# A change to a kernel

A Trainium2 kernel in raw Bass. Each change is traced through the code before it is run; then its result is given, and at the end why.

## The inputs

From the reference program:

~~~python
kernel_name = 'mk_hybrid_d4_jaxref_r8_26cd5c'
~~~

The reference program's inputs, by name, type and shape:

~~~text
L0_attn_a_x: float32 [1, 1024, 256]
L0_attn_a_Wq: float32 [256, 256]
L0_attn_a_Wk: float32 [256, 256]
L0_attn_a_Wv: float32 [256, 256]
L0_attn_a_Wo: float32 [256, 256]
L0_attn_b_norm_scale: float32 [256]
L0_attn_b_split_scale: float32 [256]
L0_attn_b_Wq: float32 [256, 256]
L0_attn_b_Wk: float32 [128, 256]
L0_attn_b_Wv: float32 [128, 256]
L0_attn_b_Wo: float32 [256, 256]
L0_ffn_ln1_w: float32 [256]
L0_ffn_ln2_w: float32 [256]
L0_ffn_Wq: float32 [256, 256]
L0_ffn_Wk: float32 [256, 256]
L0_ffn_Wv: float32 [256, 256]
L0_ffn_Wo: float32 [256, 256]
L0_ffn_A: float32 [256, 16]
L0_ffn_B: float32 [16, 1024]
L0_ffn_W_in_base: float32 [1024, 256]
L0_ffn_W_up_base: float32 [1024, 256]
L0_ffn_W_down: float32 [256, 1024]
L1_attn_a_Wq: float32 [16, 256]
L1_attn_a_Wk: float32 [16, 256]
L1_attn_a_Wog: float32 [256, 256]
L1_attn_a_Wig: float32 [256, 256]
L1_attn_a_Wo: float32 [256, 256]
L1_attn_a_g_norm_w: float32 [256]
L1_attn_b_W: float32 [256, 256]
L1_attn_b_b: float32 [256]
L1_ffn_gate_weight: float32 [32, 256]
L1_ffn_gate_up_proj: float32 [32, 192, 256]
L1_ffn_down_proj: float32 [32, 256, 96]
L2_attn_a_W_Q: float32 [16, 128, 256]
L2_attn_a_W_K: float32 [16, 128, 256]
L2_attn_a_W_V: float32 [16, 128, 256]
L2_attn_a_W_O: float32 [16, 256, 128]
L2_attn_b_wq: float32 [2048, 256]
L2_attn_b_wk: float32 [2048, 256]
L2_attn_b_wv: float32 [2048, 256]
L2_attn_b_wo: float32 [256, 2048]
L2_attn_b_q_norm_w: float32 [128]
L2_attn_b_k_norm_w: float32 [128]
L2_attn_b_rope_cos: float32 [256, 64]
L2_attn_b_rope_sin: float32 [256, 64]
L2_ffn_gate_w: float32 [704, 256]
L2_ffn_up_w: float32 [704, 256]
L2_ffn_down_w: float32 [256, 704]
L2_ffn_gate_s: float32 [704]
L2_ffn_up_s: float32 [704]
L2_ffn_down_s: float32 [256]
L3_attn_a_Wq: float32 [16, 256, 16]
L3_attn_a_bq: float32 [16, 16]
L3_attn_a_Wk: float32 [16, 256, 16]
L3_attn_a_bk: float32 [16, 16]
L3_attn_a_Wv: float32 [16, 256, 16]
L3_attn_a_bv: float32 [16, 16]
L3_attn_a_Wo: float32 [256, 256]
L3_attn_a_bo: float32 [256]
L3_attn_b_W_xproj: float32 [160, 256]
L3_attn_b_W_dt: float32 [256, 128]
L3_attn_b_b_dt: float32 [256]
L3_attn_b_A: float32 [256, 16]
L3_attn_b_D: float32 [256]
L3_ffn_W_base: float32 [256, 256]
L3_ffn_b_base: float32 [256]
L3_ffn_A_s: float32 [256, 16]
L3_ffn_B_s: float32 [16, 256]
L3_ffn_A_r: float32 [6, 256, 16]
L3_ffn_B_r: float32 [6, 16, 256]
L3_ffn_W_router: float32 [256, 6]
L3_ffn_b_router: float32 [6]
~~~

## The kernel

This version passes the check below. Parts that the changes do not touch are left out, as marked.

~~~python
from contextlib import ExitStack
import concourse.bass as bass
import numpy as np
from concourse import mybir
ALU = mybir.AluOpType
ACT = mybir.ActivationFunctionType
AX = mybir.AxisListType.X
F32 = mybir.dt.float32
BF16 = mybir.dt.bfloat16
U32 = mybir.dt.uint32
P = 128
TOK = 1024
D = 256
NT = TOK // P
DC = D // P
HALF = 512
MASKED = -1.0e30
class Core:
    def __init__(self, nc, dram, whole):
        self.nc = nc
        self.dram = dram
        self.old = []
        self.count = 0
        def sb(name, shape, dt=F32):
            return whole.enter_context(nc.sbuf_tensor(name, shape, dt))
        self.x = sb("x", [P, NT, D])
        self.hT = sb("hT", [P, DC, TOK])
        self.ident = sb("ident", [P, P])
# ... lines 29 to 32 left out
class Stage:
    def __init__(self, core, name):
        self.core, self.nc, self.name = core, core.nc, f"{name}{core.count}"
# ... lines 36 to 38 left out
    def sem(self, name):
        s = self.nc.alloc_semaphore(f"{self.name}_{name}")
        self.sems.append(s)
        return s
    def sb(self, name, shape, dt=F32):
        return self.stack.enter_context(self.nc.sbuf_tensor(f"{self.name}_{name}", shape, dt))
    def psum(self, name, shape, dt=F32):
        return self.stack.enter_context(self.nc.psum_tensor(f"{self.name}_ps_{name}", shape, dt))
# ... lines 47 to 54 left out
        self.block = self.nc.Block(no_gpsimd_drain=True)
# ... lines 56 to 62 left out
        self.core.old = self.sems
# ... lines 64 to 74 left out
        loaded, zeroed, ones_set = st.sem("loaded"), st.sem("zeroed"), st.sem("ones_set")
        block = st.opened
        @block.sync
        def _(sp):
            for c in range(2):
                half = slice(c * NT // 2, (c + 1) * NT // 2)
                sp.dma_start(x[:, half, :], core.dram["x"].rearrange("(t p) d -> p t d", p=P)[:, half, :]
                             ).then_inc(loaded, 16)
            sp.wait_ge(loaded, 32)
# ... lines 84 to 103 left out
        block = st.opened
        @block.sync
        def _(sp):
            for c in range(2):
                half = slice(c * NT // 2, (c + 1) * NT // 2)
                sp.dma_start(out.rearrange("(t p) d -> p t d", p=P)[:, half, :], core.x[:, half, :]
                             ).then_inc(stored, 16)
            sp.wait_ge(stored, 32)
def early(core, stack, name, loads):
    tiles = [stack.enter_context(core.nc.sbuf_tensor(f"{name}{core.count}_early{n}", shape, F32))
             for n, (shape, _) in enumerate(loads)]
    return tiles, [(to, source) for to, (_, source) in zip(tiles, loads)]
def normalise(core, outs, second=None, keep=False, rows=None, loads=()):
    nc, x = core.nc, core.x
    with Stage(core, "norm") as st:
        block = st.opened
# ... lines 120 to 123 left out
        turned = [st.psum(f"turned{n}", [P, HALF]) for n in range(4)]
# ... lines 125 to 130 left out
        columns_in, loaded = st.sem("columns_in"), st.sem("loaded")
        @block.sync
        def _(sp):
            for n, c, w in columns:
                sp.dma_start(column_sb[n, c][:], core.dram[w]).then_inc(columns_in, 16)
            for to, source in loads:
                sp.dma_start(to[:], source).then_inc(loaded, 16)
            if loads:
                sp.wait_ge(loaded, 16 * len(loads))
        @block.gpsimd
        def _(pool):
            st.clear_old(pool)
            if keep:
                for t in range(NT):
                    pool.wait_ge(tile_done, t + 1)
                    nc.gpsimd.tensor_tensor(x[:, t, :], x[:, t, :], h[:, t, :], ALU.add
                                            ).then_inc(sums, 1)
        @block.vector
        def _(dve):
# ... lines 150 to 156 left out
            nc.vector.tensor_scalar(spread[:], mv[:, :, 1], 1e-5, None, ALU.add).then_inc(variance, 1)
# ... lines 158 to 162 left out
            if second:
                kind, eps = second
                dve.wait_ge(squared, NT)
                nc.vector.tensor_scalar(spread[:], square_sum[:], 1.0 / D, eps if kind == "rms" else 0.0,
                                        ALU.mult, ALU.add).then_inc(variance, 1)
# ... lines 168 to 176 left out
            for n, (dst, ws) in enumerate(outs):
                if ws:
                    dve.wait_ge(columns_in, 16 * len(columns))
                for half in range(2):
                    for c in range(DC):
# ... lines 182 to 184 left out
                        src = turned[2 * half + c][:]
                        to = dst[:, c, half * HALF:(half + 1) * HALF]
                        if not ws:
                            nc.vector.tensor_copy(to, src).then_inc(written_dve, 1)
# ... lines 189 to 191 left out
                        else:
                            nc.vector.tensor_scalar(to, src, column_sb[n, 0][:, c:c + 1],
# ... lines 194 to 196 left out
        def _(act):
            act.wait_ge(variance, 2 * NT + 1)
            nc.scalar.activation(spread[:], spread[:], ACT.Sqrt).then_inc(root, 1)
            if second:
                for t in range(NT):
# ... lines 202 to 204 left out
                    nc.scalar.activation(squares[:, t % 2, :], h[:, t, :], ACT.Square,
                                         accum_out=square_sum[:, t:t + 1]).then_inc(squared, 1)
                act.wait_ge(variance, 2 * NT + 2)
                nc.scalar.activation(spread[:], spread[:], ACT.Sqrt).then_inc(root, 1)
            for n, (dst, ws) in enumerate(outs):
                if ws:
                    act.wait_ge(columns_in, 16 * len(columns))
                for half in range(2):
                    for c in range(DC):
                        if half == 0 or len(ws) >= 2:
                            continue
                        act.wait_ge(turned_ready, 2 * half + c + 1)
                        src = turned[2 * half + c][:]
                        to = dst[:, c, half * HALF:(half + 1) * HALF]
                        if ws:
                            nc.scalar.mul(to, src, column_sb[n, 0][:, c:c + 1]).then_inc(written_act, 1)
                        else:
                            nc.scalar.copy(to, src).then_inc(written_act, 1)
        @block.tensor
        def _(pe):
            for half in range(2):
                for c in range(DC):
                    for i in range(4):
                        t = 4 * half + i
                        pe.wait_ge(tile_done, (NT if second else 0) + t + 1)
# ... lines 230 to 443 stand in the diff
SPLIT = HD * len(TERMS)
WITH_MAX = SPLIT + 3
UNITS = [(kt, half) for half in range(2) for kt in range(4 * half + 4)]
STACKED = 16 * 2 * len(TERMS)
PIECES = [(j, t, c) for j in range(4) for t in range(NT) for c in range(1 + t // 4)]
def narrow_loads(core, stack, name, bias=False):
    loads = [([P, DC, 3 * D], core.dram[f"{name}_wn"])]
    if bias:
        loads += [([P, 4], core.dram[f"{name}_bn"]), ([P, D], core.dram[f"{name}_v_bias"].broadcast_to([P, D]))]
    return early(core, stack, name, loads)
def narrow_attention(core, name, loaded, bias=False, out_bias=None, into=None):
    nc = core.nc
    with ExitStack() as layer:
        count = core.count
        def sb(part, shape, dt=F32):
            return layer.enter_context(nc.sbuf_tensor(f"{name}{count}_{part}", shape, dt))
        oT = sb("oT", [P, QUADS, TOK])
        with ExitStack() as inner:
            def inner_sb(part, shape, dt=F32):
                return inner.enter_context(nc.sbuf_tensor(f"{name}{count}_{part}", shape, dt))
# ... lines 464 to 466 left out
            project_and_split(core, name, loaded, parts_dram, qs, ks, v, bias)
            weigh_values(core, name, parts_dram, qs, ks, v, oT)
        project_heads(core, name, oT, out_bias, into)
def stack_parts(sp, qs, ks, parts_dram, i, signal):
    for to, n in ((qs, i // 2 * 2), (ks, i // 2 * 2 + 1)):
        rows = slice(i % 2 * 4 * HD, (i % 2 * 4 + 4) * HD)
        for s, term in enumerate(TERMS):
            sp.dma_start(to[s * HD:(s + 1) * HD, 4 * i:4 * i + 4, :],
                         parts_dram[n, term[n % 2], rows].rearrange("(h d) t -> d h t", h=4)
                         ).then_inc(signal, 16)
def project_and_split(core, name, loaded, parts_dram, qs, ks, v, bias):
    nc, hT = core.nc, core.hT
    with Stage(core, f"{name}p") as st:
        block = st.opened
# ... lines 481 to 487 left out
        projected, v_ready, filled, stacked = (st.sem("projected"), st.sem("v_ready"), st.sem("filled"),
# ... lines 489 to 491 left out
        def store_parts(engine, n, signal):
            for i, ready in enumerate((firsts, seconds, thirds)):
                engine.wait_ge(ready, n + 1)
                engine.dma_start(parts_dram[n, i], parts[n][i][:]).then_inc(signal, 16)
        @block.sync
        def _(sp):
            for n in range(2):
                store_parts(sp, n, stored)
            sp.wait_ge(stored, 16 * 6)
            stack_parts(sp, qs, ks, parts_dram, 0, stacked)
            sp.wait_ge(stacked, STACKED)
        @block.gpsimd
        def _(pool):
            nc.gpsimd.memset(v[:], 0.0).then_inc(filled, 1)
            pool.wait_ge(filled, 1)
            nc.gpsimd.memset(v[:, :, :, :, HD:HD + 1], 1.0).then_inc(filled, 1)
            pool.wait_ge(filled, 2)
            nc.gpsimd.memset(ks[SPLIT:WITH_MAX, :, :], 1.0).then_inc(ones_in, 1)
            st.clear_old(pool)
            pool.wait_ge(ones_in, 1)
        @block.tensor
        def _(pe):
            for n in range(4):
# ... lines 515 to 522 left out
                last.then_inc(projected, 1)
# ... lines 524 to 531 left out
        def _(act):
            for n in range(4):
                act.wait_ge(projected, n + 1)
# ... lines 535 to 537 left out
                else:
                    nc.scalar.copy(whole[n][:], ps[n % 2][:]).then_inc(wholes, 1)
                act.wait_ge(wholes, n + 1)
                nc.scalar.copy(parts[n][0][:], whole[n][:]).then_inc(firsts, 1)
# ... lines 542 to 570 left out
def weigh_values(core, name, parts_dram, qs, ks, v, oT):
# ... lines 572 to 574 left out
    FREE = 2
# ... lines 576 to 579 left out
    with Stage(core, f"{name}w") as st:
        block = st.opened
# ... lines 582 to 589 left out
        ps_scores = [st.psum(f"scores{n}", [P, 2, HALF]) for n in range(2)]
        ps_out = st.psum("out", [P, HALF])
        scored, peaked, combined = st.sem("scored"), st.sem("peaked"), st.sem("combined")
        parted, part_step, max_turned = st.sem("parted"), st.sem("part_step"), st.sem("max_turned")
        max_kept, max_in, stacked = st.sem("max_kept"), st.sem("max_in"), st.sem("stacked")
        rescored, exped, added = st.sem("rescored"), st.sem("exped"), st.sem("added")
# ... lines 596 to 714 left out
            def weigh(i, s):
                n = s // 2
                at = first_query(n)
                act.wait_ge(rescored, i * SLOTS + (s + 1))
                act.wait_ge(added, i * NU + (n + 1))
                nc.scalar.activation(weights[s % 4][:, :, at:], ps_scores[s % 2][:, :, at:], ACT.Exp,
                                     scale=HD ** -0.5).then_inc(exped, 1)
# ... lines 722 to 736 left out
            def find_max(i, n):
                j, t, c = PIECES[n]
                dve.wait_ge(scored, i * NP + (n + 1))
                width = min((t + 1) * P - c * HALF, HALF)
                nc.vector.tensor_reduce(piece_max[:, j, t, c:c + 1], ps_max[n % MAX_BANKS][:, 0:width], AX, ALU.max,
                                        negate=True).then_inc(peaked, 1)
# ... lines 743 to 779 left out
    lots = [(half, q) for half in range(2) for q in range(QUADS)]
    with Stage(core, f"{name}o") as st:
        block = st.opened
        wo = st.sb("wo", [P, QUADS, D])
# ... lines 784 to 789 left out
        wo_in, ready, biased = st.sem("wo_in"), st.sem("ready"), st.sem("biased")
        turned, inverted, spread, divided = st.sem("turned"), st.sem("inverted"), st.sem("spread"), st.sem("divided")
# ... lines 792 to 798 left out
        def _(sp):
            sp.dma_start(wo[:], core.dram[f"{name}_won"]).then_inc(wo_in, 16)
            if out_bias:
                sp.dma_start(o_bias[:], core.dram[out_bias].broadcast_to([P, D])).then_inc(wo_in, 16)
        @block.gpsimd
        def _(pool):
            st.clear_old(pool)
            if out_bias:
                pool.wait_ge(wo_in, 32)
                nc.gpsimd.tensor_tensor(x[:], x[:], o_bias[:].unsqueeze(1).broadcast_to([P, NT, D]), ALU.add
                                        ).then_inc(biased, 1)
# ... lines 810 to 834 left out
        def _(act):
            act.wait_ge(inverted, 1)
            widen(nc.scalar.copy, 1)
# ... lines 838 to 861 left out
    nc, x, hT = core.nc, core.x, core.hT
    scale = P ** -0.5 / softcap
    NU = len(UNITS)
    with ExitStack() as layer:
        rows = layer.enter_context(nc.sbuf_tensor(f"{name}_rows", [P, NT, heads * P], F32))
        wo = layer.enter_context(nc.sbuf_tensor(f"{name}_wo", [P, heads, D], F32))
# ... lines 868 to 875 left out
            turned, power = st.sb("turned", [P, 2 * NT]), st.sb("power", [P, 2 * NT])
# ... lines 877 to 880 left out
            keep = st.sb("keep", [P, P])
            turns, pair = st.sb("turns", [P, 4, heads]), st.sb("pair", [P, 2, heads])
# ... lines 883 to 887 left out
            wo_in, turns_in = st.sem("wo_in"), st.sem("turns_in")
            made, kept, filled = st.sem("made"), st.sem("kept"), st.sem("filled")
            squares_summed, meaned, inverted = st.sem("squares_summed"), st.sem("meaned"), st.sem("inverted")
            scored, capped, exped, masked = st.sem("scored"), st.sem("capped"), st.sem("exped"), st.sem("masked")
            summed, sum_inverted, scaled = st.sem("summed"), st.sem("sum_inverted"), st.sem("scaled")
# ... lines 893 to 1048 left out
                def weigh(h, u):
                    kt, half, at = span(u)
                    act.wait_ge(capped, h * NU + (u + 1 + THREE))
                    act.wait_ge(summed, h * NT + (TILES - 4 if u < 4 else TILES))
                    nc.scalar.activation(weights[u][:, at:], tanhs[u % 3][:, at:], ACT.Exp, scale=softcap
                                         ).then_inc(exped, 1)
# ... lines 1055 to 1125 left out
        block = st.opened
        turned = [st.sb(f"turned{n}", [P, HALF]) for n in range(3)]
        ps_turn = [st.psum(f"turn{n}", [P, HALF]) for n in range(3)]
        ps_y = [st.psum(f"y{n}", [P, HALF]) for n in range(2)]
        rows_turned, ready = st.sem("rows_turned"), st.sem("ready")
        kept = [st.sem("kept_dve"), st.sem("kept_act")]
        added = st.sem("added")
        lots = [(t, a) for t in range(NT) for a in range(0, chunks, 4)]
# ... lines 1134 to 1137 left out
        def _(pool):
            st.clear_old(pool)
# ... lines 1140 to 1165 left out
        def _(act):
            for n in range(1, NL, 2):
                copy_lot(act, nc.scalar.copy, n)
# ... lines 1169 to 1183 left out
    nc, hT = core.nc, core.hT
# ... lines 1185 to 1189 left out
        rows = layer.enter_context(nc.sbuf_tensor(f"{name}_rows", [P, NT, heads * P], F32))
        wo = layer.enter_context(nc.sbuf_tensor(f"{name}_wo", [P, heads, D], F32))
# ... lines 1192 to 1198 left out
            negmax, row_sum, inverse = st.sb("negmax", [P, NT]), st.sb("row_sum", [P, NT]), st.sb("inverse", [P, NT])
# ... lines 1200 to 1203 left out
            wo_in, made, kept = st.sem("wo_in"), st.sem("made"), st.sem("kept")
            scored, peaked, maxed, exped = st.sem("scored"), st.sem("peaked"), st.sem("maxed"), st.sem("exped")
            turned, first_kept, second_kept = st.sem("turned"), st.sem("first_kept"), st.sem("second_kept")
            summed, inverted, scaled = st.sem("summed"), st.sem("inverted"), st.sem("scaled")
# ... lines 1208 to 1217 left out
            def _(sp):
                for h in range(heads):
                    if h >= 2:
                        sp.wait_ge(made, (h - 1) * NM)
                    sp.dma_start(w[h % 2][:], core.dram[f"{name}_w"][h]).then_inc(w_in[h % 2], 16)
                sp.dma_start(wo[:], core.dram[f"{name}_wo"]).then_inc(wo_in, 16)
                sp.wait_ge(wo_in, 16)
            @block.gpsimd
            def _(pool):
                st.clear_old(pool)
# ... lines 1228 to 1315 left out
                def exp(h, i):
                    act.wait_ge(maxed, h * NT + (i + 1))
                    act.wait_ge(turned, h * NB + (banks(i - 2) + NB))
                    nc.scalar.activation(probs[i % 2][:, 0:width(i)], ps_scores[i % 2][:, 0:width(i)], ACT.Exp,
                                         bias=negmax[:, i:i + 1], scale=scale, accum_out=row_sum[:, i:i + 1]
                                         ).then_inc(exped, 1)
# ... lines 1322 to 1346 left out
                def find_max(h, i):
                    dve.wait_ge(scored, h * NT + (i + 1))
                    nc.vector.tensor_reduce(negmax[:, i:i + 1], ps_scores[i % 2][:, 0:width(i)], AX, ALU.max,
                                            negate=True).then_inc(peaked, 1)
                    dve.wait_ge(peaked, h * NT + (i + 1))
                    nc.vector.tensor_scalar(negmax[:, i:i + 1], negmax[:, i:i + 1], scale, None, ALU.mult
                                            ).then_inc(maxed, 1)
# ... lines 1354 to 1384 left out
def gated_feed_forward(core, name, tiles, body, source=None, scaled=False, low_rank=None, combine=None,
                       down_scale=None):
    nc, x = core.nc, core.x
    hT = source if source is not None else core.hT
    UNITS = 2 * body
    TURNS = tiles // body
    FREE = 4
# ... lines 1392 to 1395 left out
        block = st.opened
# ... lines 1397 to 1406 left out
        ps_out = [st.psum(f"out{n}", [P, HALF]) for n in range(4)]
        w_in = [st.sem(f"w_in{n}") for n in range(2)]
# ... lines 1409 to 1519 left out
        def sb(name, shape):
            return layer.enter_context(core.nc.sbuf_tensor(f"ff{count}_{name}", shape, F32))
# ... lines 1522 to 1524 left out
        loaded, loads = narrow_loads(core, layer, "L0f")
# ... lines 1526 to 1533 left out
        block = st.opened
# ... lines 1535 to 1537 left out
        ps_turn = [st.psum(f"turn{n}", [P, HALF]) for n in range(4)]
        ps_factor = [st.psum(f"factor{n}", [16, HALF]) for n in range(2)]
        ps_low = [st.psum(f"low{n}", [16, HALF]) for n in range(2)]
        a_in, turned, kept = st.sem("a_in"), st.sem("turned"), st.sem("kept")
        factored, tanhed = st.sem("factored"), st.sem("tanhed")
        @block.sync
        def _(sp):
            sp.dma_start(a[:], core.dram["L0f_A"]).then_inc(a_in, 16)
        @block.gpsimd
        def _(pool):
            st.clear_old(pool)
# ... lines 1549 to 1568 left out
        def _(act):
            for half in range(2):
                act.wait_ge(factored, half + 1)
                nc.scalar.activation(factor[:, half * HALF:(half + 1) * HALF], ps_factor[half][:], ACT.Tanh
                                     ).then_inc(tanhed, 1)
# ... lines 1574 to 1591 left out
        loaded, loads = early(core, stack, "experts", [
            ([P, DC, EXPERTS], core.dram["L1f_router"]),
            ([P, EXPERTS], core.dram["expert_number"].broadcast_to([P, EXPERTS]))])
        normalise(core, [(core.hT, [])], loads=loads)
# ... lines 1596 to 1599 left out
    nc, hT = core.nc, core.hT
    with Stage(core, "route") as st:
        block = st.opened
        logits, p = st.sb("logits", [P, NT, EXPERTS]), st.sb("p", [P, NT, EXPERTS])
        peak, total, inverse = st.sb("peak", [P, NT]), st.sb("total", [P, NT]), st.sb("inverse", [P, NT])
# ... lines 1605 to 1610 left out
        ps_turn = [st.psum(f"turn{n}", [EXPERTS, HALF]) for n in range(2)]
        step, projected, exped = st.sem("step"), st.sem("projected"), st.sem("exped")
        shifted, ready, turned = st.sem("shifted"), st.sem("ready"), st.sem("turned")
# ... lines 1614 to 1620 left out
        def _(sp):
            sp.wait_ge(copied, 2)
            sp.dma_start(combine, weightsT[:]).then_inc(stored, 16)
            sp.wait_ge(stored, 16)
        @block.gpsimd
        def _(pool):
            st.clear_old(pool)
# ... lines 1628 to 1641 left out
        def _(act):
            act.wait_ge(shifted, 1)
            nc.scalar.activation(p[:], logits[:], ACT.Exp).then_inc(exped, 1)
# ... lines 1645 to 1689 left out
    nc, x, hT = core.nc, core.x, core.hT
    with ExitStack() as layer:
        (w, bias), loads = early(core, layer, "decay", [([P, DC, D], core.dram["L1b_w"]),
                                                        ([P, DC], core.dram["L1b_b"])])
        normalise(core, [(core.hT, [])], loads=loads)
        st = layer.enter_context(Stage(core, "decay"))
        block = st.opened
# ... lines 1697 to 1699 left out
        projected, decays, feeds = st.sem("projected"), st.sem("decays"), st.sem("feeds")
        scanned, turned = st.sem("scanned"), st.sem("turned")
        @block.gpsimd
        def _(pool):
            st.clear_old(pool)
# ... lines 1705 to 1721 left out
        def _(act):
            for e in range(DC):
                for half in range(2):
                    act.wait_ge(projected, 2 * e + half + 1)
                    nc.scalar.activation(lam[:, e, half * HALF:(half + 1) * HALF], ps_lam[2 * e + half][:],
                                         ACT.Sigmoid, bias=bias[:, e:e + 1]).then_inc(decays, 1)
# ... lines 1728 to 1742 left out
    nc, x, hT = core.nc, core.x, core.hT
    LOW = RANK * (1 + ROUTES)
    with ExitStack() as layer:
        loaded, loads = early(core, layer, "low", [
            ([P, DC, LOW + ROUTES], core.dram["L3f_w1"]), ([P, DC, D], core.dram["L3f_base"]),
            ([LOW + 1, D], core.dram["L3f_w2"]),
            ([P, ROUTES], core.dram["L3f_router_bias"].broadcast_to([P, ROUTES])),
            ([P, ROUTES], core.dram["expert_number"][:, 0:ROUTES].broadcast_to([P, ROUTES]))])
        w1, base, w2, router_bias, number = loaded
        normalise(core, [(core.hT, [])], loads=loads)
        st = layer.enter_context(Stage(core, "low"))
# ... lines 1754 to 1770 left out
        def _(pool):
            nc.gpsimd.memset(zeros[:], 0.0).then_inc(zeroed, 1)
            nc.gpsimd.memset(p[:], -1.0).then_inc(filled, 1)
            nc.gpsimd.memset(z[:], 1.0).then_inc(filled, 1)
            st.clear_old(pool)
# ... lines 1776 to 1803 left out
        def _(act):
            act.wait_ge(shifted, 1)
            act.wait_ge(filled, 1)
            nc.scalar.activation(p[:, :, 0:ROUTES], shifted_logits[:], ACT.Exp).then_inc(exped, 1)
            act.wait_ge(turned, 2)
            nc.scalar.copy(zT[:, HALF:], ps_turn[1][:]).then_inc(kept_act, 1)
# ... lines 1810 to 1864 left out
def scan_states(core, wx, wdt, bias, a, skip, bc):
    nc, x, hT = core.nc, core.x, core.hT
    UNITS = 2 * STATES
# ... lines 1868 to 2015 left out
CHUNK = 64
KEYS = 16
def linear_attention(core):
    nc = core.nc
    with ExitStack() as layer:
        def sb(name, shape):
            return layer.enter_context(nc.sbuf_tensor(f"la_{name}", shape, F32))
# ... lines 2023 to 2053 left out
        def _(pool):
            st.clear_old(pool)
# ... lines 2056 to 2111 left out
def chunks(core, h, anchored_q, anchored_k, decayed_q, kept_k, chunk_decay, o):
    nc = core.nc
    NC = 2 * NT
    with Stage(core, "chunks") as st:
# ... lines 2116 to 2129 left out
        def _(sp):
            sp.dma_start(mask[:], core.dram["chunk_mask"]).then_inc(in_, 16)
        @block.gpsimd
        def _(pool):
            nc.gpsimd.memset(states[:, 0, :], 0.0).then_inc(zeroed, 1)
            st.clear_old(pool)
        @block.tensor
        def _(pe):
# ... lines 2138 to 2151 left out
            for c in range(NC):
                t, at = place(c)
# ... lines 2154 to 2163 left out
        def _(act):
            for n in range(4):
                act.wait_ge(o_ready, n + 1)
                nc.scalar.copy(o[:, 2 * n:2 * n + 2, :], ps_o[n % 2][:].rearrange("p (t d) -> p t d", t=2)
                               ).then_inc(o_kept, 1)
# ... lines 2169 to 2183 left out
def gate_and_project(core, o):
    nc, x, hT = core.nc, core.x, core.hT
    with Stage(core, "gate") as st:
# ... lines 2187 to 2193 left out
        ps_turn = [st.psum(f"turn{n}", [P, HALF]) for n in range(4)]
        ps_go = [st.psum(f"go{n}", [P, HALF]) for n in range(2)]
        ps_y = [st.psum(f"y{n}", [P, HALF]) for n in range(2)]
        in_, turned, kept, gone = st.sem("in"), st.sem("turned"), st.sem("kept"), st.sem("gone")
        squared, root, step, silued = st.sem("squared"), st.sem("root"), st.sem("step"), st.sem("silued")
        gated, r_turned, r_kept, y_ready = st.sem("gated"), st.sem("r_turned"), st.sem("r_kept"), st.sem("y_ready")
        y_added, mean_ready = st.sem("y_added"), st.sem("mean_ready")
        @block.sync
        def _(sp):
            sp.dma_start(w[:], core.dram["L1a_w"]).then_inc(in_, 16)
            sp.dma_start(norm_w[:], core.dram["L1a_norm"]).then_inc(in_, 16)
        @block.gpsimd
        def _(pool):
            st.clear_old(pool)
        @block.tensor
        def _(pe):
# ... lines 2210 to 2234 left out
            for t in range(NT):
                pe.wait_ge(r_kept, 2 if t < 4 else 4)
                if t % 2 == 0 and t >= 4:
                    pe.wait_ge(y_added, t // 2 - 1)
# ... lines 2239 to 2242 left out
                if t % 2:
                    last.then_inc(y_ready, 1)
        @block.scalar
        def _(act):
            for t in range(NT):
                if t >= 2:
                    act.wait_ge(squared, t - 1)
                nc.scalar.activation(squares[:, t % 2, :], o[:, t, :], ACT.Square,
                                     accum_out=square_sum[:, t:t + 1]).then_inc(squared, 1)
# ... lines 2252 to 2258 left out
        def _(dve):
# ... lines 2260 to 2265 left out
            nc.vector.tensor_scalar(square_sum[:], square_sum[:], 1.0 / D, 1e-5, ALU.mult, ALU.add
                                    ).then_inc(mean_ready, 1)
            dve.wait_ge(root, 1)
            link(nc.vector.reciprocal(inverse[:], square_sum[:]))
# ... lines 2270 to 2276 left out
            for n in range(4):
                dve.wait_ge(r_turned, n + 1)
                c = n % 2
                nc.vector.tensor_scalar(rT[:, c, n // 2 * HALF:(n // 2 + 1) * HALF], ps_turn[n][:],
                                        norm_w[:, c:c + 1], None, ALU.mult).then_inc(r_kept, 1)
            for n in range(4):
                dve.wait_ge(y_ready, n + 1)
                two = x[:, 2 * n:2 * n + 2, :]
                nc.vector.tensor_tensor(two, two, ps_y[n % 2][:].rearrange("p (t d) -> p t d", t=2), ALU.add
                                        ).then_inc(y_added, 1)
def build(nc, dram, out, first, last):
    with ExitStack() as whole:
        core = Core(nc, dram, whole)
        load_input(core)
        layers = [
            attention_layer_0a, feed_forward_0, attention_layer_0b, feed_forward_0,
            linear_attention, experts, decay_scan, experts,
            attention_layer_2a, ternary_feed_forward, attention_layer_2b, ternary_feed_forward,
            attention_layer_3a, low_rank_experts, state_space, low_rank_experts,
        ]
        for layer in layers[first:last]:
            layer(core)
        store_output(core, out)
def attention_layer_0a(core):
    with ExitStack() as layer:
        loaded, loads = narrow_loads(core, layer, "L0a")
# ... lines 2303 to 2310 stand in the diff
def attention_layer_2b(core):
    normalise(core, [(core.hT, [])])
    capped_attention(core, "L2b", 16, 50.0)
def attention_layer_3a(core):
    with ExitStack() as layer:
        loaded, loads = narrow_loads(core, layer, "L3a", bias=True)
        normalise(core, [(core.hT, [])], loads=loads)
        narrow_attention(core, "L3a", loaded, bias=True, out_bias="L3a_bo")
def rows_in_chunks(w):
    k, n = w.shape
    return np.ascontiguousarray(w.reshape(k // P, P, n).transpose(1, 0, 2))
def column_pairs(v):
    return np.ascontiguousarray(v.reshape(-1, P).T)
def spread_heads(w, group, heads, hd):
    to = np.zeros((w.shape[0], P), w.dtype)
    for j in range(heads):
        h = group * heads + j
        to[:, j * (P // heads):j * (P // heads) + hd] = w[:, h * hd:(h + 1) * hd]
    return to
def attention_weights(wq, wk, wv, groups, heads, hd, shared_kv):
    out = []
    for g in range(groups):
        q = spread_heads(wq, g, heads, hd)
        if shared_kv:
            k = np.concatenate([wk[:, g * hd:(g + 1) * hd]] * heads, 1)
            v = wv[:, g * hd:(g + 1) * hd]
        else:
            k = spread_heads(wk, g, heads, hd)
            v = wv[:, g * heads * hd:(g + 1) * heads * hd]
# ... lines 2340 to 2415 left out
def kernel(**inputs):
# ... lines 2417 to 2420 left out
    dram = {n: nc.dram_tensor(f"in_{n}", v.shape, mybir.dt.from_np(v.dtype), kind="ExternalInput").ap()
# ... lines 2422 to 2426 left out
~~~

## The check

Each version is built for the chip and then run in the instruction-level simulator with its race detector on. The run must end, and the outputs must be finite and agree with the reference within bounds. A version can fail by a data race, a semaphore race, a deadlock, NaN or inf, wrong values, a read of memory that it has not written, or a refusal by the build. The simulator fills memory that was never written with NaN and refuses most reads of bytes that still belong to an earlier tile.

## Change 1, to the kernel above

~~~diff
--- before.py
+++ after.py
@@ -230,214 +230,193 @@
                         last = nc.tensor.transpose(turned[2 * half + c][:, i * P:(i + 1) * P],
                                                    h[:, t, c * P:(c + 1) * P], core.ident[:])
                     last.then_inc(turned_ready, 1)
-def attention(core, name, groups, heads, hd, scale):
+def paired_attention(core, name, loaded):
     nc, x, hT = core.nc, core.x, core.hT
-    gw = heads * hd
-    stride = P // heads
-    total = groups * gw
-    NCH = total // P
-    items = [(j, t) for j in range(heads) for t in range(NT)]
+    GROUPS, HD2 = 2, 64
+    items = [(g, t) for g in range(GROUPS) for t in range(NT)]
     NI = len(items)
-    FREE = 1
+    w, wo = loaded
     with Stage(core, name) as st:
         block = st.opened
-        w = st.sb("w", [P, DC, 2 * P + hd])
-        wo = st.sb("wo", [P, NCH, D])
-        qT, kT = st.sb("qT", [P, TOK]), st.sb("kT", [P, TOK])
-        v = st.sb("v", [P, NT, hd])
-        probs = [st.sb(f"probs{n}", [P, TOK]) for n in range(2)]
-        probsT = [st.sb(f"probsT{n}", [P, TOK]) for n in range(2)]
-        negmax, rowsum, rowinv = st.sb("negmax", [P, NI]), st.sb("rowsum", [P, NI]), st.sb("rowinv", [P, NI])
-        rows = st.sb("rows", [P, NT, total])
-        ps_scores = [st.psum(f"scores{n}", [P, TOK]) for n in range(2)]
+        qT, kT = st.sb("qT", [P, GROUPS, TOK]), st.sb("kT", [P, GROUPS, TOK])
+        v = st.sb("v", [P, GROUPS, NT, HD2])
+        probs = [[st.sb(f"probs{n}_{j}", [P, TOK]) for j in range(2)] for n in range(2)]
+        probsT = [st.sb(f"probsT{n}", [P, 2, TOK]) for n in range(2)]
+        negmax, rowsum, rowinv = (st.sb("negmax", [P, 2 * NI]), st.sb("rowsum", [P, 2 * NI]),
+                                  st.sb("rowinv", [P, 2 * NI]))
+        outT = st.sb("outT", [P, GROUPS, TOK])
+        ps_scores = [st.psum(f"scores{j}", [P, TOK]) for j in range(2)]
         ps_turn = [st.psum(f"turn{n}", [P, HALF]) for n in range(2)]
-        ps_out = st.psum("out", [P, HALF])
-        w_in, wo_in, projected = st.sem("w_in"), st.sem("wo_in"), st.sem("projected")
-        v_kept, k_kept, q_kept = st.sem("v_kept"), st.sem("k_kept"), st.sem("q_kept")
-        scored, maxed, exped = st.sem("scored"), st.sem("maxed"), st.sem("exped")
-        turned, first_kept, second_kept = st.sem("turned"), st.sem("first_kept"), st.sem("second_kept")
-        summed, inverted, scaled = st.sem("summed"), st.sem("inverted"), st.sem("scaled")
-        rows_turned, rowsT_kept = st.sem("rows_turned"), st.sem("rowsT_kept")
-        out_ready, out_added = st.sem("out_ready"), st.sem("out_added")
-        peaked = st.sem("peaked")
-        @block.sync
-        def _(sp):
-            sp.dma_start(w[:], core.dram[f"{name}_w"][0]).then_inc(w_in, 16)
-            sp.dma_start(wo[:], core.dram[f"{name}_wo"]).then_inc(wo_in, 16)
-            with sp.Fori(1, groups) as g:
-                sp.wait_ge(projected, 3 * g)
-                sp.dma_start(w[:], core.dram[f"{name}_w"][bass.ds(g, 1)].rearrange("a p c n -> (a p) c n")
-                             ).then_inc(w_in, 16)
+        ps_out, ps_y = st.psum("out", [P, 4, P]), st.psum("y", [P, 2, D])
+        projected, q_kept, k_kept, v_kept = st.sem("projected"), st.sem("q_kept"), st.sem("k_kept"), st.sem("v_kept")
+        scored, maxed, exped, inverted = st.sem("scored"), st.sem("maxed"), st.sem("exped"), st.sem("inverted")
+        normed, turned = st.sem("normed"), st.sem("turned")
+        kept_act, kept_dve = st.sem("kept_act"), st.sem("kept_dve")
+        summed, out_kept, y_ready, y_added = st.sem("summed"), st.sem("out_kept"), st.sem("y_ready"), st.sem("y_added")
+        def wait_lot(engine, lot):
+            i, r = divmod(lot, 4)
+            if r < 2:
+                engine.wait_ge(kept_act, 2 * i + r + 1)
+            else:
+                engine.wait_ge(kept_dve, 2 * i + r - 1)
         @block.gpsimd
         def _(pool):
             st.clear_old(pool)
         @block.tensor
         def _(pe):
-            for s in (scored, turned, summed):
-                pe.sem_inc(s, FREE)
-            with pe.Fori(0, groups) as g:
-                pe.wait_ge(w_in, g * 16 + 16)
-                pe.wait_ge(exped, FREE + g * NI)
-                for t in range(NT):
-                    for c in range(DC):
-                        last = nc.tensor.matmul(ps_scores[0][:, t * P:t * P + hd], hT[:, c, t * P:(t + 1) * P],
-                                                w[:, c, 2 * P:], start=(c == 0), stop=(c == DC - 1))
-                last.then_inc(projected, 1)
+            def project_qk(g, which, to):
                 for half in range(2):
                     for c in range(DC):
-                        last = nc.tensor.matmul(ps_scores[1][:, half * HALF:(half + 1) * HALF], w[:, c, P:2 * P],
+                        last = nc.tensor.matmul(to[:, half * HALF:(half + 1) * HALF],
+                                                w[:, g, c, which * P:(which + 1) * P],
                                                 hT[:, c, half * HALF:(half + 1) * HALF],
                                                 start=(c == 0), stop=(c == DC - 1))
                 last.then_inc(projected, 1)
-                pe.wait_ge(v_kept, g + 1)
+            project_qk(0, 0, ps_scores[0])
+            project_qk(0, 1, ps_scores[1])
+            for g in range(GROUPS):
+                for t in range(NT):
+                    for c in range(DC):
+                        last = nc.tensor.matmul(ps_turn[g][:, t * HD2:(t + 1) * HD2], hT[:, c, t * P:(t + 1) * P],
+                                                w[:, g, c, 2 * P:], start=(c == 0), stop=(c == DC - 1))
+                last.then_inc(projected, 1)
+            pe.wait_ge(q_kept, 1)
+            project_qk(1, 0, ps_scores[0])
+            pe.wait_ge(k_kept, 1)
+            project_qk(1, 1, ps_scores[1])
+            def score(i):
+                g, t = items[i]
+                if i == 0:
+                    pe.wait_ge(q_kept, GROUPS)
+                    pe.wait_ge(k_kept, GROUPS)
+                else:
+                    pe.wait_ge(exped, 2 * i)
                 for half in range(2):
-                    for c in range(DC):
-                        last = nc.tensor.matmul(ps_scores[0][:, half * HALF:(half + 1) * HALF], w[:, c, 0:P],
-                                                hT[:, c, half * HALF:(half + 1) * HALF],
-                                                start=(c == 0), stop=(c == DC - 1))
-                last.then_inc(projected, 1)
-                pe.wait_ge(q_kept, g + 1)
-                pe.wait_ge(k_kept, g + 1)
-                for i in range(NI + 2):
-                    if i < NI:
-                        j, t = items[i]
-                        rows_of = slice(j * stride, j * stride + hd)
-                        if i >= 2:
-                            pe.wait_ge(exped, FREE + g * NI + (i - 1))
-                        for a in range(0, TOK, HALF):
-                            b = a + HALF
-                            last = nc.tensor.matmul(ps_scores[i % 2][:, a:b], qT[rows_of, t * P:(t + 1) * P],
-                                                    kT[rows_of, a:b], start=True, stop=True)
-                        last.then_inc(scored, 1)
-                    if 1 <= i <= NI:
-                        n = i - 1
-                        j, t = items[n]
-                        pe.wait_ge(exped, FREE + g * NI + (n + 1))
-                        for c in range(TOK // P):
-                            if c == 0:
-                                pe.wait_ge(first_kept, FREE + g * NI + n)
-                            if c == 4:
-                                pe.wait_ge(second_kept, FREE + g * NI + n)
-                            last = nc.tensor.transpose(ps_turn[c // 4][:, c % 4 * P:(c % 4 + 1) * P],
-                                                       probs[n % 2][:, c * P:(c + 1) * P], core.ident[:])
-                            if c == 3:
-                                last.then_inc(turned, 1)
-                        last.then_inc(turned, 1)
-                    if i >= 2:
-                        n = i - 2
-                        j, t = items[n]
-                        pe.wait_ge(first_kept, FREE + g * NI + (n + 1))
-                        pe.wait_ge(second_kept, FREE + g * NI + (n + 1))
-                        pe.wait_ge(scaled, FREE + g * NI + n)
-                        blocks = TOK // P
-                        for c in range(blocks):
-                            last = nc.tensor.matmul(ps_out[:, 0:hd],
-                                                    probsT[n % 2][:, c * P:(c + 1) * P], v[:, c, :],
-                                                    start=(c == 0), stop=(c == blocks - 1))
-                        last.then_inc(summed, 1)
-            pe.wait_ge(scaled, FREE + groups * NI)
-            pe.wait_ge(wo_in, 16)
-            per = min(NCH, 4)
-            lots = [(t, a) for t in range(NT) for a in range(0, NCH, per)]
-            for n in range(len(lots) + 1):
-                if n < len(lots):
-                    t, a = lots[n]
-                    if n >= 2:
-                        pe.wait_ge(rowsT_kept, n - 1)
-                    for c in range(per):
-                        last = nc.tensor.transpose(ps_turn[n % 2][:, c * P:(c + 1) * P],
-                                                   rows[:, t, (a + c) * P:(a + c + 1) * P], core.ident[:])
-                    last.then_inc(rows_turned, 1)
-                if n >= 1:
-                    t, a = lots[n - 1]
-                    pe.wait_ge(rowsT_kept, n)
-                    if a == 0 and t >= 2:
-                        pe.wait_ge(out_added, t - 1)
-                    for c in range(per):
-                        last = nc.tensor.matmul(ps_scores[t % 2][:, 0:D],
-                                                probsT[(n - 1) % 2][:, c * P:(c + 1) * P], wo[:, a + c, :],
-                                                start=(a + c == 0), stop=(a + c == NCH - 1))
-                    if a + per == NCH:
-                        last.then_inc(out_ready, 1)
+                    for j in range(2):
+                        rows = slice(j * HD2, (j + 1) * HD2)
+                        last = nc.tensor.matmul(ps_scores[j][:, half * HALF:(half + 1) * HALF],
+                                                qT[rows, g, t * P:(t + 1) * P],
+                                                kT[rows, g, half * HALF:(half + 1) * HALF], start=True, stop=True)
+                        if half:
+                            last.then_inc(scored, 1)
+            def turn(i):
+                if i == 0:
+                    pe.wait_ge(v_kept, GROUPS)
+                for r in range(4):
+                    j, half = divmod(r, 2)
+                    if half == 0:
+                        pe.wait_ge(normed, 2 * i + j + 1)
+                    lot = 4 * i + r
+                    if lot >= 2:
+                        wait_lot(pe, lot - 2)
+                    for c in range(4):
+                        at = half * HALF + c * P
+                        last = nc.tensor.transpose(ps_turn[r % 2][:, c * P:(c + 1) * P],
+                                                   probs[i % 2][j][:, at:at + P], core.ident[:])
+                    last.then_inc(turned, 1)
+            def weigh(i):
+                g, t = items[i]
+                wait_lot(pe, 4 * i + 1)
+                wait_lot(pe, 4 * i + 3)
+                if i >= 4:
+                    pe.wait_ge(out_kept, i - 3)
+                for kt in range(NT):
+                    for j in range(2):
+                        last = nc.tensor.matmul(ps_out[j * HD2:(j + 1) * HD2, i % 4, :], v[:, g, kt, :],
+                                                probsT[i % 2][:, j, kt * P:(kt + 1) * P],
+                                                start=(kt == 0), stop=(kt == NT - 1))
+                last.then_inc(summed, 1)
+            def project(t):
+                pe.wait_ge(out_kept, NT + t + 1)
+                if t >= 2:
+                    pe.wait_ge(y_added, t - 1)
+                for g in range(GROUPS):
+                    last = nc.tensor.matmul(ps_y[:, t % 2, :], outT[:, g, t * P:(t + 1) * P], wo[:, g, :],
+                                            start=(g == 0), stop=(g == GROUPS - 1))
+                last.then_inc(y_ready, 1)
+            for s in range(NI + 3):
+                if s < NI:
+                    score(s)
+                if 1 <= s <= NI:
+                    turn(s - 1)
+                if 2 <= s <= NI + 1:
+                    weigh(s - 2)
+                if s >= NT + 3:
+                    project(s - NT - 3)
         @block.scalar
         def _(act):
-            for s in (exped, first_kept):
-                act.sem_inc(s, FREE)
-            with act.Fori(0, groups) as g:
-                act.wait_ge(projected, 3 * g + 1)
-                act.wait_ge(summed, FREE + g * NI)
-                vps = ps_scores[0][:].rearrange("p (t c) -> p t c", t=NT)[:, :, 0:hd]
-                nc.scalar.copy(v[:], vps).then_inc(v_kept, 1)
-                act.wait_ge(projected, 3 * g + 3)
-                nc.scalar.copy(qT[:], ps_scores[0][:]).then_inc(q_kept, 1)
-                for i in range(NI + 1):
-                    if i < NI:
-                        j, t = items[i]
-                        act.wait_ge(maxed, g * NI + (i + 1))
-                        turns = 2 * (i - 1) if i >= 2 else 0
-                        act.wait_ge(turned, FREE + g * (2 * NI) + turns)
-                        if i >= 2:
-                            act.wait_ge(inverted, g * NI + (i - 1))
-                        nc.scalar.activation(probs[i % 2][:], ps_scores[i % 2][:], ACT.Exp,
-                                             bias=negmax[:, i:i + 1], scale=scale,
-                                             accum_out=rowsum[:, i:i + 1]).then_inc(exped, 1)
-                    if i >= 1:
-                        n = i - 1
-                        j, t = items[n]
-                        act.wait_ge(turned, FREE + g * (2 * NI) + (2 * n + 1))
-                        act.wait_ge(summed, FREE + g * NI + max(n - 1, 0))
-                        nc.scalar.copy(probsT[n % 2][:, 0:HALF], ps_turn[0][:]).then_inc(first_kept, 1)
+            for g in range(GROUPS):
+                act.wait_ge(projected, 1 + 4 * g)
+                nc.scalar.mul(qT[:, g, :], ps_scores[0][:], HD2 ** -0.5).then_inc(q_kept, 1)
+                if g == 0:
+                    for n in range(GROUPS):
+                        act.wait_ge(projected, 3 + n)
+                        nc.scalar.copy(v[:, n], ps_turn[n][:].rearrange("p (t d) -> p t d", t=NT)
+                                       ).then_inc(v_kept, 1)
+            def keep_out(i):
+                g, t = items[i]
+                act.wait_ge(summed, i + 1)
+                nc.scalar.copy(outT[:, g, t * P:(t + 1) * P], ps_out[:, i % 4, :]).then_inc(out_kept, 1)
+            def keep_turned(i, r):
+                act.wait_ge(turned, 4 * i + r + 1)
+                if i >= 2:
+                    act.wait_ge(summed, i - 1)
+                nc.scalar.copy(probsT[i % 2][:, r // 2, r % 2 * HALF:(r % 2 + 1) * HALF], ps_turn[r % 2][:]
+                               ).then_inc(kept_act, 1)
+            def exp(i, j):
+                act.wait_ge(maxed, 2 * i + j + 1)
+                if i >= 2:
+                    act.wait_ge(turned, 4 * (i - 1))
+                n = 2 * i + j
+                nc.scalar.activation(probs[i % 2][j][:], ps_scores[j][:], ACT.Exp, bias=negmax[:, n:n + 1],
+                                     accum_out=rowsum[:, n:n + 1]).then_inc(exped, 1)
+            for s in range(NI + 3):
+                if s >= 3:
+                    keep_out(s - 3)
+                if 1 <= s <= NI:
+                    keep_turned(s - 1, 0)
+                    keep_turned(s - 1, 1)
+                if s < NI:
+                    exp(s, 0)
+                    exp(s, 1)
         @block.vector
         def _(dve):
-            for s in (second_kept, scaled):
-                dve.sem_inc(s, FREE)
-            with dve.Fori(0, groups) as g:
-                dve.wait_ge(projected, 3 * g + 2)
-                dve.wait_ge(scored, FREE + g * NI)
-                nc.vector.tensor_copy(kT[:], ps_scores[1][:]).then_inc(k_kept, 1)
-                for i in range(NI + 2):
-                    if i < NI:
-                        j, t = items[i]
-                    if i < NI:
-                        dve.wait_ge(scored, FREE + g * NI + (i + 1))
-                        dve.wait_ge(exped, FREE + g * NI + max(i - 1, 0))
-                        nc.vector.tensor_reduce(negmax[:, i:i + 1], ps_scores[i % 2][:], AX,
-                                                ALU.max, negate=True).then_inc(peaked, 1)
-                        dve.wait_ge(peaked, g * NI + (i + 1))
-                        nc.vector.tensor_scalar(negmax[:, i:i + 1], negmax[:, i:i + 1], scale, None,
-                                                ALU.mult).then_inc(maxed, 1)
-                    if 1 <= i <= NI:
-                        n = i - 1
-                        j, t = items[n]
-                        dve.wait_ge(turned, FREE + g * (2 * NI) + (2 * n + 2))
-                        dve.wait_ge(summed, FREE + g * NI + max(n - 1, 0))
-                        nc.vector.tensor_copy(probsT[n % 2][:, HALF:], ps_turn[1][:]).then_inc(second_kept, 1)
-                        dve.wait_ge(exped, FREE + g * NI + (n + 1))
-                        nc.vector.reciprocal(rowinv[:, n:n + 1], rowsum[:, n:n + 1]).then_inc(inverted, 1)
-                    if i >= 2:
-                        n = i - 2
-                        j, t = items[n]
-                        dve.wait_ge(inverted, g * NI + (n + 1))
-                        dve.wait_ge(summed, FREE + g * NI + (n + 1))
-                        to = rows[:, t, bass.ds(g * gw + j * hd, hd)]
-                        src = ps_out[:, 0:hd]
-                        nc.vector.tensor_scalar(to, src, rowinv[:, n:n + 1], None, ALU.mult
-                                                ).then_inc(scaled, 1)
-            per = min(NCH, 4)
-            lots = [(t, a) for t in range(NT) for a in range(0, NCH, per)]
+            for g in range(GROUPS):
+                dve.wait_ge(projected, 2 + 4 * g)
+                nc.vector.tensor_copy(kT[:, g, :], ps_scores[1][:]).then_inc(k_kept, 1)
+            def find_max(i, j):
+                n = 2 * i + j
+                dve.wait_ge(scored, n + 1)
+                nc.vector.tensor_reduce(negmax[:, n:n + 1], ps_scores[j][:], AX, ALU.max, negate=True
+                                        ).then_inc(maxed, 1)
+            def normalise_row(i):
+                for j in range(2):
+                    n = 2 * i + j
+                    dve.wait_ge(exped, n + 1)
+                    nc.vector.reciprocal(rowinv[:, n:n + 1], rowsum[:, n:n + 1]).then_inc(inverted, 1)
+                    dve.wait_ge(inverted, n + 1)
+                    nc.vector.tensor_scalar(probs[i % 2][j][:], probs[i % 2][j][:], rowinv[:, n:n + 1], None, ALU.mult
+                                            ).then_inc(normed, 1)
+            def keep_turned(i, r):
+                dve.wait_ge(turned, 4 * i + r + 1)
+                if i >= 2:
+                    dve.wait_ge(summed, i - 1)
+                nc.vector.tensor_copy(probsT[i % 2][:, r // 2, r % 2 * HALF:(r % 2 + 1) * HALF], ps_turn[r % 2][:]
+                                      ).then_inc(kept_dve, 1)
             def add_out(t):
-                src = ps_scores[t % 2][:, 0:D]
-                nc.vector.tensor_tensor(x[:, t, :], x[:, t, :], src, ALU.add).then_inc(out_added, 1)
-            for n in range(len(lots)):
-                t, a = lots[n]
-                dve.wait_ge(rows_turned, n + 1)
-                nc.vector.tensor_copy(probsT[n % 2][:, 0:per * P], ps_turn[n % 2][:, 0:per * P]
-                                      ).then_inc(rowsT_kept, 1)
-                if a + per == NCH and t >= 1:
-                    dve.wait_ge(out_ready, t)
-                    add_out(t - 1)
-            dve.wait_ge(out_ready, NT)
-            add_out(NT - 1)
+                dve.wait_ge(y_ready, t + 1)
+                nc.vector.tensor_tensor(x[:, t, :], x[:, t, :], ps_y[:, t % 2, :], ALU.add).then_inc(y_added, 1)
+            for s in range(NI + 3):
+                if 1 <= s <= NI:
+                    normalise_row(s - 1)
+                if s < NI:
+                    find_max(s, 0)
+                    find_max(s, 1)
+                if 1 <= s <= NI:
+                    keep_turned(s - 1, 2)
+                    keep_turned(s - 1, 3)
+                if s >= NT + 3:
+                    add_out(s - NT - 3)
 HEADS, HD = 16, 16
 QUADS = HEADS // 4
 TERMS = [(0, 0), (0, 1), (1, 0), (1, 1), (0, 2), (2, 0)]
@@ -2303,8 +2282,12 @@
         normalise(core, [(core.hT, [])], loads=loads)
         narrow_attention(core, "L0a", loaded)
 def attention_layer_0b(core):
-    normalise(core, [(core.hT, ["L0b_norm", "L0b_split"])], second=("norm", 1e-8), keep=True)
-    attention(core, "L0b", groups=2, heads=2, hd=64, scale=0.125)
+    with ExitStack() as layer:
+        loaded, loads = early(core, layer, "L0b", [
+            ([P, 2, DC, 2 * P + 64], core.dram["L0b_w"].rearrange("g p c n -> p g c n")),
+            ([P, 2, D], core.dram["L0b_wo"])])
+        normalise(core, [(core.hT, ["L0b_norm", "L0b_split"])], second=("norm", 1e-8), keep=True, loads=loads)
+        paired_attention(core, "L0b", loaded)
 def attention_layer_2a(core):
     normalise(core, [(core.hT, [])])
     wide_attention(core, "L2a", 16, 128 ** -0.5)
~~~

### Trace

1. The hunks.
- Hunk 1 replaces `attention` by `paired_attention`. New SBUF tiles: `qT`, `kT` [P, 2, 1024], `v` [P, 2, 8, 64], four `probs`, two `probsT` [P, 2, 1024], `outT`. PSUM: `ps_scores[0..1]` [P, 1024], `ps_turn[0..1]` [P, 512], `ps_out` [P, 4, 128], `ps_y` [P, 2, 256]. New semaphores include `normed`, `kept_act`, `kept_dve`, `out_kept`, `y_ready`, `y_added`. The `Fori` loops, the `FREE` pre-increments and the sync block with `w_in`, `wo_in` are removed. NI = 16.
- Hunk 2 loads `w` [P, 2, 2, 320] and `wo` [P, 2, 256] through `early`, passed as `loads` to `normalise`.

2. Weights. In `normalise` the loads increment `loaded`, and `sp.wait_ge(loaded, 16 * len(loads))` = 32 stands inside that stage's block. That replaces `w_in` and `wo_in`. The lines that close a stage are left out. The rearrange `g p c n -> p g c n` acts on the DRAM side and keeps 320 contiguous elements; `w[:, g, c, 0:128]` is q, `128:256` is k, `256:` is v, as in the old slices.

3. PSUM space. A bank holds 512 fp32. Scores take 2 × 2 banks, turns 2 × 1, `ps_out` 4 × 128 = 512 values is 1 bank, and `ps_y` 2 × 256 = 512 values is 1 bank. The total is 8 of 8. All four slots of `ps_out` lie in one bank, and both slots of `ps_y` lie in one bank, each across all 128 partitions. SBUF of the stage: 8 + 8 + 4 + 16 + 16 + 8 KiB plus 7 KiB of weights, far under the limit.

4. `projected`. TensorE increments in this order: q0 → 1, k0 → 2, v0 → 3, v1 → 4, q1 → 5, k1 → 6. ScalarE waits `1 + 4 * g` = 1, 5 for q and `3 + n` = 3, 4 for v. VectorE waits `2 + 4 * g` = 2, 6 for k. Every value matches. The second projections wait `q_kept` 1 and `k_kept` 1 before overwriting the scores. `score(0)` waits for both at 2, and `turn(0)` waits `v_kept` 2 before reusing `ps_turn`. The v matmuls open a group per t in one bank, but each group finishes c = 0, 1 before the next `start`, so no partial sum is lost.

5. Scores. `score(i)` waits `exped` ≥ 2i: both exps of item i−1 are done, and each followed its `maxed`. The two heads use PE rows 0–63 and 64–127, different row tiles, and write `ps_scores[0]` and `ps_scores[1]`, different banks. `scored` reaches n+1 on the half = 1 matmul of head j; the Trainium skill, "TensorE: Matmul & The Clock Gate", states that matmuls complete in program order, so half 0 is done too. `find_max` reads, then `exp` waits `maxed`, which serialises the two readers. The scale 0.125 now sits in `qT`, so `negmax` needs no scaling.

6. `probs` and turns. `exp(i)` for i ≥ 2 waits `turned` ≥ 4(i−1); for i = 2 that is 4, all lots of item 0, which also followed `normed` 2. In `wait_lot`, lot 0 → `kept_act` 1, lot 1 → 2, lot 2 → `kept_dve` 1, lot 3 → 2, lot 6 → `kept_dve` 3. `turn` waits for lot−2, the previous user of bank `r % 2`. `keep_turned` waits `summed` ≥ i−1, so `weigh(i−2)` has released `probsT[i % 2]`. This ring is closed.

7. Deadlock? In step s, `turn(s−1)` needs `normed` from VectorE step s, which needs only `exped` of ScalarE step s−1. VectorE's `find_max(s)` needs `score(s)`, issued before `turn(s−1)`. ScalarE's `keep_out(s−3)` needs `weigh(s−3)` from TensorE step s−1. `project(t)` at s = t+11 needs `out_kept` ≥ t+9, given by `keep_out(t+8)`, first in ScalarE step t+11. At s = 18, `project(7)` needs `out_kept` 16 and `y_added` 6, both reachable. No cycle forms.

8. Values of `weigh`. The output is v transposed times `probsT`, [64, 128], at partitions j·64. The two interleaved groups use quadrants 0–1 and 2–3 of the bank, so each `start` clears only its own bits. `outT[:, g]` has rows j·64 + d, matching chunk g of `wo`, since the old `rows` column was g·128 + j·64 + d. The arithmetic agrees with the old version.

9. `ps_out`: does a guard separate TensorE's write from ScalarE's read of that bank? `keep_out(i)` waits `summed` ≥ i+1 and reads `ps_out[:, i % 4, :]` in ScalarE step i+3. `weigh(i+1)` writes slot (i+1) % 4 in TensorE step i+3. Its explicit `out_kept` wait is for item i−3 only. It also waits `wait_lot(pe, 4(i+1)+1)`, `kept_act` ≥ 2(i+1)+2, from `keep_turned(i+1, 1)`, issued in ScalarE step i+2, before `keep_out(i)`. With i = 0: `keep_out(0)` starts once `summed` is 1. `weigh(1)` stands in TensorE step 3 behind `score(3)` and `turn(2)`.

10. Those earlier TensorE waits matter. In `turn(2)`, r = 2 has lot 10 and waits for lot 8: `kept_act` ≥ 5, which is `keep_turned(2, 0)`. That copy is issued in ScalarE step 3 after `keep_out(0)`. The Trainium skill, "PSUM — Partial Sum Buffer", calls the ScalarE queue strict FIFO; that gives issue order. So `weigh(1)` follows an instruction issued after the read, and the suspicion narrows to completion order. At the tail the chain is absent: `turn` runs only for s ≤ 16. At s = 17, `weigh(15)` waits `kept_act` 32, `kept_dve` 32 and `out_kept` 12. The preceding `project(5)` at s = 16 waited `out_kept` 14, meaning item 13. `keep_out(14)` in ScalarE step 17 needs only `summed` 15, given at s = 16. Nothing orders `weigh(15)` writing slot 3 against `keep_out(14)` reading slot 2, in the same bank and quadrants.

11. `ps_y`. `add_out(t)` waits `y_ready` ≥ t+1 and reads `ps_y[:, t % 2, :]`. `project(t+1)` writes the other half of the bank after `y_added` ≥ t, which covers `add_out(t−1)` only. For t = 0: `add_out(0)` is last in VectorE step 11. `project(1)` in TensorE step 12 follows `turn(11)`, needing `normed` 23, from `normalise_row(11)` in VectorE step 12, issued after `add_out(0)`. The chain holds by issue order through s = 16. At s = 17, `project(6)` waits `out_kept` 15 and `y_added` 5; `weigh(15)` waits `kept_dve` 32, from `keep_turned(15, 3)`, which precedes `add_out(5)` in VectorE step 16. So `add_out(5)` on half 1 is unordered with `project(6)` on half 0. At s = 18, `project(7)` waits `y_added` 6 while `add_out(6)` reads freely.

12. Weighing. The bytes in steps 10 and 11 are disjoint, but the PSUM page states that a different address in the same bank × quadrant still collides and must be guarded by bank. The old code placed alternate outputs in `ps_scores[t % 2]`, separate banks. Counts, space and values close. The unordered pairs `add_out(5)`/`project(6)`, `keep_out(14)`/`weigh(15)` and `add_out(6)`/`project(7)` lack a semaphore edge on every schedule, so the forecast is a PSUM bank conflict in the pipeline's tail, reported as a data race.

Verdict before the run: it fails with a data race (chance of passing: 22 in 100).

### Result

The version failed with a data race.

~~~text
PsumBankConflict: PSUM bank conflict (core 0): Activation READ(L0b12_ps_out) and the earlier PE WRITE(L0b12_ps_out) both use PSUM bank 6, partitions 0-31, and nothing orders them: the earlier instruction is PE instruction #2779 and engine Activation is only synchronized with PE instructions through #2770.
Prior Instruction I-6188 :  PE Matmult out=[dt.float32@L0b12_ps_out_set+384:[[512, 64], [1, 128]]] in=[dt.float32@L0b12_probsT1_set+384:[[2048, 128], [1, 128]], dt.float32@L0b12_v_set+704:[[1024, 128], [1, 64]]] start_tensor_calc=False stop_tensor_calc=False tile_size=(128, 64) tile_position=(0, 0) 
Current Instruction I-6429 : ACT TensorCopy wait:S[L0b12_summed]>=15 out=[dt.float32@L0b12_outT_set+1792:[[2048, 128], [1, 128]]] in=[dt.float32@L0b12_ps_out_set+256:[[512, 128], [1, 128]]]  update:S[L0b12_out_kept]++1
~~~

## Trying a fix

Step 10 found it: the Activation READ at offset +256, behind `summed` >= 15, is `keep_out(14)`; PE #2779 at +384 is `weigh(15)`, beyond #2770. `weigh(i)` must wait for `out_kept` i. Step 11's pairs on `ps_y` need `y_added` t; no bank is spare.

~~~diff
--- before.py
+++ after.py
@@ -319,6 +319,6 @@
                 wait_lot(pe, 4 * i + 1)
                 wait_lot(pe, 4 * i + 3)
-                if i >= 4:
-                    pe.wait_ge(out_kept, i - 3)
+                if i >= 1:
+                    pe.wait_ge(out_kept, i)
                 for kt in range(NT):
                     for j in range(2):
@@ -329,6 +329,6 @@
             def project(t):
                 pe.wait_ge(out_kept, NT + t + 1)
-                if t >= 2:
-                    pe.wait_ge(y_added, t - 1)
+                if t >= 1:
+                    pe.wait_ge(y_added, t)
                 for g in range(GROUPS):
                     last = nc.tensor.matmul(ps_y[:, t % 2, :], outT[:, g, t * P:(t + 1) * P], wo[:, g, :],
~~~

Each write of `ps_out` or `ps_y` now follows the last read of its bank. The new risk is a deadlock, but `keep_out(i-1)` needs only `weigh(i-1)` and work issued before `weigh(i)`, and `add_out(t-1)` needs only work issued before `project(t)`. Every new count is reached, and space is unchanged. The other banks appear guarded; a later fault or wrong values hidden by the early stop remain the main doubt. Chance of passing: 88 in 100.

The patched version passed the check.

The run confirms that the two waits together clear the check; nothing was run on a chip. The patch cures the printed fault: a write into either shared bank now waits for every earlier read there. It gives up no lawful overlap: through s = 16 the chains of steps 10 and 11 already ordered these pairs, and in the three tail pairs the overlap was the fault. The slots `i % 4` and `t % 2` stay, but slots of one bank cannot be written by one engine while another reads them. The `ps_y` wait was not tested alone.

## Why change 1 failed

The Trainium skill, "PSUM — Partial Sum Buffer", has two engines on one bank × quadrant collide even at disjoint columns; on a chip the read would raise `PSUM_COLLISION`, and mostly return wrong data, where the two overlap in time (not run). Before the change, `pe.wait_ge(scaled, FREE + g * NI + n)` guarded `ps_out`, and `ps_scores[t % 2]` kept neighbouring outputs in separate banks.

The trace in hindsight. The forecast was right. Step 10 decided it, with step 3 placing the slots in one bank. Step 12 listed three pairs without ranking them; TensorE issues `weigh(15)` before `project(6)`, and the reported pair is the `ps_out` one.

The `ps_y` pairs of step 11 stand in the code, but no message names them, and the patched version passed with both waits in place. Step 10's doubt over completion order: the checker reported no earlier item, likely accepting ScalarE's queue order, which settles nothing about the chip. Step 2 rested on the left-out lines that close a stage.

To carry over. When a ring of slots is packed into one PSUM bank, check that accesses by two different engines to any slots of that bank × quadrant are ordered, by a wait of their own or by a chain of others. Here each TensorE write had to follow the latest earlier read of any slot, not only of its own. Run the last trips by hand, where the stages that ordered the pair indirectly no longer run.
